# A change to a kernel

A Trainium2 kernel in Tile for eight cores. Each change is traced through the code before it is run; then its result is given, and at the end why.

## The inputs

From the reference program:

~~~python
kernel_name = 'mk_decoder_postln_d1_seqx_r4_b8bfa3'
~~~

The reference program's inputs, by name, type and shape, before any split over the cores:

~~~text
x: bfloat16 [4, 512, 256]
ctx_1024: bfloat16 [4, 512, 256]
L0_attn_w_q: bfloat16 [256, 256]
L0_attn_w_k: bfloat16 [256, 256]
L0_attn_w_v: bfloat16 [256, 256]
L0_attn_w_o: bfloat16 [256, 256]
L0_xattn_w_sim: bfloat16 [768]
L0_xattn_b_sim: bfloat16 [1]
L0_xattn_W_qv: bfloat16 [1024, 256]
L0_xattn_b_qv: bfloat16 [256]
L0_ffn_router_w: bfloat16 [160, 256]
L0_ffn_expert_bias: bfloat16 [160]
L0_ffn_w_gate: bfloat16 [160, 128, 256]
L0_ffn_w_down: bfloat16 [160, 256, 128]
L0_ffn_w_gate_shared: bfloat16 [128, 256]
L0_ffn_w_down_shared: bfloat16 [256, 128]
~~~

## The kernel

This version passes the check below.

~~~python
from contextlib import ExitStack
from concourse import bass, mybir
from concourse.libnrt import PhysicalAddress, get_dma_mask_from_physical, logical_to_physical_core_id
F32 = mybir.dt.float32
BF = mybir.dt.bfloat16
I32 = mybir.dt.int32
AF = mybir.ActivationFunctionType
OP = mybir.AluOpType
AX = mybir.AxisListType
P = 128
NE = 160
NCH = 10
EARLY = 3
KM = 28
KH = 64
CAP = 32
def input_shard_spec():
    return {
        "x": (("core_a", "core_b"), None, None),
        "ctx_1024": (("core_a", "core_b"), None, None),
    }
def kernel(tc, ins, outs):
    nc = tc.nc
    out = outs[0]
    x = ins["x"]
    ctx = ins["ctx_1024"]
    pid = nc.partition_id()
    half = pid % 2
    with (
        tc.tile_pool(name="const", bufs=1) as const,
        tc.tile_pool(name="wpool", bufs=1) as wpool,
        tc.tile_pool(name="work", bufs=2) as work,
        tc.tile_pool(name="dram", bufs=1, space=bass.MemoryType.DRAM) as dram,
        tc.tile_pool(name="mid", bufs=2) as mid,
        ExitStack() as ps_moe,
        ExitStack() as ps_front,
    ):
        psS = ps_front.enter_context(tc.tile_pool(name="psS", bufs=3, space=bass.MemoryType.PSUM))
        psA = ps_front.enter_context(tc.tile_pool(name="psA", bufs=2, space=bass.MemoryType.PSUM))
        def big():
            return psS.tile([P, 1024], F32, name="big")
        def acc():
            return psA.tile([P, 512], F32, name="acc")
        CH = 8192
        W = wpool.tile([P, NCH * CH], BF, name="W")
        class Arena:
            def __init__(self, lo, hi):
                self.off, self.hi = lo, hi
            def tile(self, shape, dt, parts=P):
                n = 1
                for d in shape:
                    n *= d
                ne = n * (2 if dt == F32 else 1)
                ne += ne % 2
                assert self.off + ne <= self.hi, (self.off, ne, self.hi)
                v = W[0:parts, self.off:self.off + ne]
                self.off += ne
                if dt == F32:
                    v = v.bitcast(F32)
                v = v[:, 0:n]
                if len(shape) == 2:
                    v = v.rearrange("p (a b) -> p a b", a=shape[0])
                elif len(shape) == 3:
                    v = v.rearrange("p (a b c) -> p a b c", a=shape[0], b=shape[1])
                elif len(shape) == 4:
                    v = v.rearrange("p (a b c d) -> p a b c d", a=shape[0], b=shape[1], c=shape[2])
                return v
        arA = Arena(9 * 4096, 14 * 4096)
        arX = Arena(14 * 4096, 18 * 4096)
        arR = Arena(18 * 4096, 20 * 4096)
        nc.scalar.preload_act_table_set("natural_log_exp_and_others")
        def after(a, b):
            tc.add_manual_dep(
                a.ins, b.ins.name,
                mybir.DependencyInfo(mybir.DependencyClass.Sync, mybir.DependencyReason.DATA), reason="order",
            )
        x_nat = arA.tile([4, 256], BF)
        xr = x[0, :, :].rearrange("(h p t) d -> p h t d", p=P, t=2)
        nc.sync.dma_start(out=x_nat[:, 0:2], in_=xr[:, 0])
        nc.scalar.dma_start(out=x_nat[:, 2:4], in_=xr[:, 1])
        def load_nat(q, name):
            t = arA.tile([2, 256], BF)
            q.dma_start(out=t[:], in_=ins[name][:, :].rearrange("(t p) d -> p t d", p=P))
            return t
        wk_n = load_nat(nc.sync, "L0_attn_w_k")
        wq_n = load_nat(nc.scalar, "L0_attn_w_q")
        wv_n = load_nat(nc.sync, "L0_attn_w_v")
        def load_wT(name, rows, kk=2, ar=None):
            t = ar.tile([kk, rows], BF) if ar else const.tile([P, kk, rows], BF, name=name + "T")
            nc.sync.dma_start_transpose(out=t[:], in_=ins[name][:, :])
            return t
        woT = load_wT("L0_attn_w_o", 256, ar=arX)
        cT = arX.tile([2, 512], BF)
        nc.sync.dma_start_transpose(out=cT[:], in_=ctx[0, :, :])
        rwT = load_wT("L0_ffn_router_w", NE, ar=arR)
        wgsT = load_wT("L0_ffn_w_gate_shared", P)
        wdsT = load_wT("L0_ffn_w_down_shared", 256, 1)
        c_nat = arX.tile([4, 256], BF)
        nc.scalar.dma_start(out=c_nat[:], in_=ctx[0, :, :].rearrange("(t p) d -> p t d", p=P))
        wqv = arX.tile([8, 256], BF)
        nc.scalar.dma_start(out=wqv[:], in_=ins["L0_xattn_W_qv"][:, :].rearrange("(t p) d -> p t d", p=P))
        ident = arR.tile([P], F32)
        nc.gpsimd.memset(ident[:], 0.0)
        nc.gpsimd.affine_select(
            out=ident[:], in_=ident[:], compare_op=OP.not_equal, fill=1.0,
            base=0, pattern=[[-1, P]], channel_multiplier=1,
        )
        identb = const.tile([P, P], BF, name="identb")
        nc.vector.tensor_copy(identb[:], ident[:])
        wkP = arA.tile([2, 16, 32], BF)
        wqP = arA.tile([2, 16, 32], BF)
        nc.vector.memset(wkP[:], 0.0)
        nc.vector.memset(wqP[:], 0.0)
        vA = arA.tile([4, 16, 17], BF)
        nc.gpsimd.memset(vA[:], 1.0)
        mps = [arA.tile([2, 4, 32], BF) for _ in range(2)]
        for m in mps:
            nc.gpsimd.memset(m[:], 0.0)
        ones_f = arR.tile([P], F32, 1)
        nc.gpsimd.memset(ones_f[:], 1.0)
        ones_b = arR.tile([P], BF, 1)
        nc.gpsimd.memset(ones_b[:], 1.0)
        epst = const.tile([P, 1], F32, name="epst")
        nc.vector.memset(epst[:], 1e-5)
        x1b = arX.tile([2, 257], BF)
        nc.gpsimd.memset(x1b[:], 1.0)
        onesP = const.tile([P, P], BF, name="onesP")
        nc.gpsimd.memset(onesP[:], 1.0)
        upper = const.tile([P, P], BF, name="upper")
        nc.gpsimd.memset(upper[:], 1.0)
        nc.gpsimd.affine_select(
            out=upper[:], in_=upper[:], compare_op=OP.is_gt, fill=0.0,
            base=0, pattern=[[1, P]], channel_multiplier=-1,
        )
        hot = const.tile([P, 2], BF, name="hot")
        nc.gpsimd.memset(hot[:], 0.0)
        kiota = const.tile([P, KH], BF, name="kiota")
        nc.gpsimd.iota(kiota[:], pattern=[[1, KH]], base=0, channel_multiplier=0, allow_small_or_imprecise_dtypes=True)
        eid = work.tile([P, 2], I32, name="eid", bufs=1)
        nc.gpsimd.iota(eid[:], pattern=[[P, 2]], base=0, channel_multiplier=1)
        elo = work.tile([P, 2], I32, name="elo", bufs=1)
        nc.vector.tensor_scalar(elo[:], eid[:], 15, None, op0=OP.bitwise_and)
        eidb = const.tile([P, 2, 2], BF, name="eidb")
        nc.vector.tensor_copy(eidb[:, 0, :], eid[:])
        nc.vector.tensor_copy(eidb[:, 1, :], elo[:])
        row16 = const.tile([P, 1], F32, name="row16")
        nc.vector.tensor_reduce(
            out=row16[:], in_=ident[:].rearrange("p (j c) -> p j c", c=32)[:, :, 16:17],
            axis=AX.XY, op=OP.add,
        )
        wsim_r = arR.tile([P], BF, 6)
        nc.gpsimd.dma_start(out=wsim_r[:], in_=ins["L0_xattn_w_sim"][:].rearrange("(t p) -> t p", p=P))
        bqv = arR.tile([2, 256], BF, 1)
        for r in range(2):
            nc.gpsimd.dma_start(out=bqv[:, r, :], in_=ins["L0_xattn_b_qv"][:].rearrange("(o d) -> o d", o=1))
        ebias = arR.tile([NE], BF, 1)
        nc.gpsimd.dma_start(out=ebias[:], in_=ins["L0_ffn_expert_bias"][:].rearrange("(o d) -> o d", o=1))
        bsim = const.tile([P, 1], BF, name="bsim")
        nc.gpsimd.dma_start(out=bsim[:], in_=ins["L0_xattn_b_sim"][:].rearrange("(o d) -> o d", o=1).to_broadcast([P, 1]))
        wg_all, wd_all = ins["L0_ffn_w_gate"], ins["L0_ffn_w_down"]
        def load_chunk(ch):
            e0 = ch * 16
            c0 = ch * CH
            ts = [nc.sync.dma_start_transpose(
                out=W[:, c0 + 4096:c0 + CH].rearrange("p (k n) -> p k n", k=2),
                in_=wg_all[e0:e0 + 16, :, :].rearrange("e i h -> (e i) h"),
            )]
            for t in range(2):
                ts.append(nc.sync.dma_start_transpose(
                    out=W[:, c0 + t * 2048:c0 + (t + 1) * 2048].rearrange("p (o n) -> p o n", o=1),
                    in_=wd_all[e0:e0 + 16, :, :].rearrange("e (h t) i -> t (e h) i", t=2)[t],
                ))
            return ts
        for ch in range(EARLY):
            load_chunk(ch)
        xT = arA.tile([2, 512], BF)
        def tr_bank(srcs):
            pt = acc()
            ptb = pt[:].bitcast(BF)
            for i, b in enumerate(srcs):
                nc.tensor.transpose(ptb[:, i * P:(i + 1) * P], b, identb[:])
            return ptb
        for hx in range(2):
            ptb = tr_bank([x_nat[:, 2 * hx + t, kk * P:(kk + 1) * P] for kk in range(2) for t in range(2)])
            nc.vector.tensor_copy(
                xT[:, :, hx * 256:(hx + 1) * 256], ptb[:, 0:512].rearrange("p (k c) -> p k c", k=2),
            )
        ptb = tr_bank([wk_n[:, t, kk * P:(kk + 1) * P] for kk in range(2) for t in range(2)])
        nc.scalar.copy(
            wkP[:, :, :, 0:16], ptb[:, 0:512].rearrange("p (k h e) -> p k h e", k=2, e=16),
        )
        ptb = tr_bank([wq_n[:, t, kk * P:(kk + 1) * P] for kk in range(2) for t in range(2)])
        nc.vector.tensor_scalar(
            wqP[:, :, :, 0:16], ptb[:, 0:512].rearrange("p (k h e) -> p k h e", k=2, e=16), 0.25, None, op0=OP.mult,
        )
        xTo = arA.tile([2, 256], BF)
        nc.vector.tensor_copy(xTo[:], xT[:, :, bass.ds(half * 256, 256)])
        wvT = arA.tile([2, 256], BF)
        ptb = tr_bank([wv_n[:, t, kk * P:(kk + 1) * P] for kk in range(2) for t in range(2)])
        nc.scalar.copy(wvT[:].rearrange("p a b -> p (a b)"), ptb[:, 0:512])
        kT = arA.tile([4, 512], BF)
        qT = arA.tile([4, 256], BF)
        def project(g2):
            pk = big()
            pq = acc()
            for gi in range(2):
                g = g2 * 2 + gi
                for kk in range(2):
                    nc.tensor.matmul(
                        pk[:, gi * 512:(gi + 1) * 512],
                        lhsT=wkP[:, kk, 4 * g:4 * g + 4, :].rearrange("p h e -> p (h e)"),
                        rhs=xT[:, kk, :], start=(kk == 0), stop=(kk == 1),
                    )
                nc.scalar.activation(
                    kT[:, g, :], pk[:, gi * 512:(gi + 1) * 512], AF.Identity, bias=row16[:],
                )
                for kk in range(2):
                    nc.tensor.matmul(
                        pq[:, gi * 256:(gi + 1) * 256],
                        lhsT=wqP[:, kk, 4 * g:4 * g + 4, :].rearrange("p h e -> p (h e)"),
                        rhs=xTo[:, kk, :], start=(kk == 0), stop=(kk == 1),
                    )
                nc.vector.tensor_copy(qT[:, g, :], pq[:, gi * 256:(gi + 1) * 256])
        project(0)
        x_own = arA.tile([2, 256], BF)
        nc.gpsimd.tensor_copy(x_own[:], x_nat[:, bass.ds(half * 2, 2), :])
        qTm = arA.tile([4, 256], BF)
        pTb = [arA.tile([2, 2, 2, 256], BF) for _ in range(3)]
        oc = arA.tile([2, 256], BF)
        ocT = arA.tile([2, 256], BF)
        hbuf = arX.tile([2, 256], F32)
        x1 = arX.tile([2, 256], F32)
        x1T = arX.tile([2, 256], BF)
        z = arX.tile([2, 256], BF)
        AT = arX.tile([4, 256], BF)
        mine = arR.tile([264], F32, 1)
        nc.gpsimd.memset(mine[:], 0.0)
        mrow = const.tile([P, 2], F32, name="mrow")
        nmr = const.tile([P, 2], F32, name="nmr")
        wsim = const.tile([P, 6], F32, name="wsim")
        ps = acc()
        psb = ps[:].bitcast(BF)
        nc.tensor.transpose(psb[:, 0:6], wsim_r[:], identb[0:6, 0:6])
        nc.vector.tensor_copy(wsim[:], psb[:, 0:6])
        wsimb = const.tile([P, 6], BF, name="wsimb")
        nc.vector.tensor_copy(wsimb[:], wsim[:])
        bsimf = const.tile([P, 1], F32, name="bsimf")
        nc.vector.tensor_copy(bsimf[:], bsim[:])
        def values():
            pv = big()
            for kt in range(4):
                for kk in range(2):
                    nc.tensor.matmul(
                        pv[:, kt * 256:(kt + 1) * 256], lhsT=xT[:, kk, kt * P:(kt + 1) * P],
                        rhs=wvT[:, kk, :], start=(kk == 0), stop=(kk == 1),
                    )
            nc.vector.tensor_copy(
                vA[:, :, :, 0:16], pv[:].rearrange("p (t h e) -> p t h e", t=4, e=16),
            )
        def transpose_rows(src, dst):
            ptb = tr_bank([src[:, qt, kk * P:(kk + 1) * P] for kk in range(2) for qt in range(2)])
            nc.vector.tensor_copy(dst[:].rearrange("p a b -> p (a b)"), ptb[:, 0:512])
        def ln_stats(h):
            n = len(h)
            mv = work.tile([P, n, 2], F32, name=f"mv{n}")
            rstd = work.tile([P, n], F32, name=f"rstd{n}")
            for it in range(n):
                st = work.tile([P, 6], F32, name="st")
                nc.vector.bn_stats(out=st[:], in_=h[it])
                nc.vector.bn_aggr(out=mv[:, it, :], in_=st[:])
            nc.scalar.activation(rstd[:], mv[:, :, 1], AF.Ln, bias=epst[:])
            nc.scalar.activation(rstd[:], rstd[:], AF.Exp, scale=-0.5)
            return mv, rstd
        def ln_out(eng, o, h, mv, rstd, it):
            eng.tensor_scalar(o, h, mv[:, it, 0:1], rstd[:, it:it + 1], op0=OP.subtract, op1=OP.mult)
        def attention(exact):
            qs = qTm
            po = []
            mxs = {}
            pTs = {}
            def max_step(n):
                g, qt, hp2 = n // 4, (n % 4) // 2, n % 2
                if g not in mxs:
                    mxs[g] = work.tile([P, 2, 4], F32, name="mx")
                s = big()
                for hh in range(2):
                    j = 2 * hp2 + hh
                    nc.tensor.matmul(
                        s[:, hh * 512:(hh + 1) * 512],
                        lhsT=qT[32 * j:32 * j + 32, g, qt * P:(qt + 1) * P],
                        rhs=kT[32 * j:32 * j + 32, g, :], start=True, stop=True,
                        tile_position=(32 * j, 0),
                    )
                nc.vector.tensor_reduce(
                    out=mxs[g][:, qt, 2 * hp2:2 * hp2 + 2], in_=s[:].rearrange("p (a b) -> p a b", a=2),
                    axis=AX.X, op=OP.max, negate=True,
                )
            def max_sample(g):
                mxs[g] = work.tile([P, 2, 4], F32, name="mx")
                for hp2 in range(2):
                    s = big()
                    sv = s[:].rearrange("p (h q k) -> p h q k", h=2, q=2)
                    for qt in range(2):
                        for hh in range(2):
                            j = 2 * hp2 + hh
                            nc.tensor.matmul(
                                sv[:, hh, qt, :],
                                lhsT=qT[32 * j:32 * j + 32, g, qt * P:(qt + 1) * P],
                                rhs=kT[32 * j:32 * j + 32, g, 0:256], start=True, stop=True,
                                tile_position=(32 * j, 0),
                            )
                    nc.vector.tensor_reduce(
                        out=mxs[g][:, :, 2 * hp2:2 * hp2 + 2].rearrange("p q h -> p h q"), in_=sv,
                        axis=AX.X, op=OP.max, negate=True,
                    )
            def max_done(g):
                mp = mps[g % 2]
                nc.vector.tensor_copy(mp[:, :, :, 16], mxs[g][:])
                for qt in range(2):
                    nc.tensor.matmul(
                        po[qt][:, 272:400], lhsT=mp[:, qt, :, :].rearrange("p a b -> p (a b)"),
                        rhs=identb[:], start=True, stop=True,
                    )
                    nc.vector.tensor_tensor(
                        out=qTm[:, g, qt * P:(qt + 1) * P], in0=po[qt][:, 272:400], in1=qT[:, g, qt * P:(qt + 1) * P],
                        op=OP.add,
                    )
            def soft_av(i):
                pT = pTs[i]
                for hh in range(2):
                    h = 2 * i + hh
                    for qt in range(2):
                        for kt in range(4):
                            nc.tensor.matmul(
                                po[qt][:, h * 17:(h + 1) * 17],
                                lhsT=pT[:, kt // 2, hh, kt % 2, qt * P:(qt + 1) * P],
                                rhs=vA[:, kt, h, :], start=(kt == 0), stop=(kt == 3),
                            )
            def soft_step(n):
                g, hp2, kp = n // 4, (n % 4) // 2, n % 2
                if kp == 0:
                    pTs[n // 2] = pTb[(n // 2) % 3]
                pT = pTs[n // 2]
                s = big()
                for ki in range(2):
                    for hh in range(2):
                        j = 2 * hp2 + hh
                        kt = 2 * kp + ki
                        nc.tensor.matmul(
                            s[:, hh * 512 + ki * 256:hh * 512 + (ki + 1) * 256],
                            lhsT=kT[32 * j:32 * j + 32, g, kt * P:(kt + 1) * P],
                            rhs=qs[32 * j:32 * j + 32, g, :], start=True, stop=True,
                            tile_position=(32 * j, 0),
                        )
                nc.scalar.activation(pT[:, kp].rearrange("p a b c -> p (a b c)"), s[:], AF.Exp)
                if kp == 1 and n > 1:
                    soft_av(n // 2 - 1)
            if exact:
                po.extend(acc() for _ in range(2))
                for n in range(5):
                    max_step(n)
                max_done(0)
                max_step(5)
                for n in range(16):
                    soft_step(n)
                    if n % 4 == 3 and n < 12:
                        max_done(n // 4 + 1)
                    if n + 6 < 16:
                        max_step(n + 6)
            else:
                max_sample(0)
                project(1)
                po.extend(acc() for _ in range(2))
                max_done(0)
                soft_step(0)
                max_sample(1)
                soft_step(1)
                values()
                max_done(1)
                for n in range(2, 16):
                    soft_step(n)
                    if n in (2, 3):
                        max_sample(n)
                        max_done(n)
            soft_av(7)
            for qt in range(2):
                pov = po[qt][:, 0:272].rearrange("p (h e) -> p h e", e=17)
                rs = work.tile([P, 16], F32, name="rs")
                nc.vector.reciprocal(rs[:], pov[:, :, 16])
                nc.vector.tensor_tensor(
                    out=oc[:, qt, :].rearrange("p (h e) -> p h e", e=16), in0=pov[:, :, 0:16],
                    in1=rs[:].unsqueeze(2).to_broadcast([P, 16, 16]), op=OP.mult,
                )
                if not exact:
                    nc.vector.tensor_scalar(okt[:, qt, :], rs[:], 1e-36, None, op0=OP.is_ge)
        def project_out(pw):
            transpose_rows(oc, ocT)
            for qt in range(2):
                for kk in range(2):
                    nc.tensor.matmul(
                        pw[:, qt * 256:(qt + 1) * 256], lhsT=ocT[:, kk, qt * P:(qt + 1) * P], rhs=woT[:, kk, :],
                        start=(kk == 0), stop=False,
                    )
                nc.tensor.matmul(
                    pw[:, qt * 256:(qt + 1) * 256], lhsT=identb[:], rhs=x_own[:, qt, :], start=False, stop=True,
                )
        def after_attention(pw, psim, pf):
            mv, rstd = ln_stats([pw[:, 0:256], pw[:, 256:512]])
            for qt in range(2):
                ln_out(nc.vector, x1b[:, qt, 0:256], pw[:, qt * 256:(qt + 1) * 256], mv, rstd, qt)
            nmean = work.tile([P, 2], F32, name="nmean")
            nc.vector.scalar_tensor_tensor(out=nmean[:], in0=mv[:, :, 0], scalar=-1.0, in1=rstd[:], op0=OP.mult, op1=OP.mult)
            for qt in range(2):
                nc.scalar.activation(
                    x1[:, qt, :], pw[:, qt * 256:(qt + 1) * 256], AF.Identity, scale=rstd[:, qt:qt + 1], bias=nmean[:, qt:qt + 1],
                )
            ptb = tr_bank([x1b[:, qt, kk * P:(kk + 1) * P] for kk in range(2) for qt in range(2)])
            nc.vector.tensor_scalar(
                z[:, 0, :], ptb[:, 0:256], wsim[:, 4:5], wsim[:, 2:3], op0=OP.mult, op1=OP.add,
            )
            nc.scalar.activation(z[:, 1, :], ptb[:, 256:512], AF.Identity, scale=wsim[:, 5:6], bias=wsim[:, 3:4])
            nc.vector.tensor_copy(x1T[:].rearrange("p a b -> p (a b)"), ptb[:, 0:512])
            pa = acc()
            for it in range(2):
                for kk in range(2):
                    nc.tensor.matmul(
                        psim[:, it * 512:(it + 1) * 512], lhsT=z[:, kk, it * P:(it + 1) * P], rhs=cT[:, kk, :],
                        start=(kk == 0), stop=(kk == 1),
                    )
            for it in range(2):
                for kk in range(2):
                    nc.tensor.matmul(
                        pa[:, it:it + 1], lhsT=x1T[:, kk, it * P:(it + 1) * P], rhs=wsimb[:, kk:kk + 1],
                        start=(kk == 0), stop=(kk == 1),
                    )
            for it in range(2):
                nc.vector.tensor_reduce(
                    out=nmr[:, it:it + 1], in_=psim[:, it * 512:(it + 1) * 512], axis=AX.X, op=OP.max, negate=True,
                )
            nc.vector.scalar_tensor_tensor(
                out=mrow[:], in0=pa[:, 0:2], scalar=bsimf[:], in1=nmr[:], op0=OP.add, op1=OP.subtract,
            )
            mm = work.tile([P, 1], F32, name="mm")
            nc.vector.tensor_tensor(out=mm[:], in0=mrow[:, 0:1], in1=mrow[:, 1:2], op=OP.max)
            pt = acc()
            nc.tensor.transpose(pt[0:1, 0:P], mm[:], ident[:])
            nc.vector.tensor_reduce(out=mine[:, 257:258], in_=pt[0:1, 0:P], axis=AX.X, op=OP.max)
            nc.tensor.matmul(pt[:, 256:257], lhsT=ones_f[:], rhs=mine[:, 257:258], start=True, stop=True)
            nloc = work.tile([P, 1], F32, name="nloc")
            nc.vector.tensor_scalar(nloc[:], pt[:, 256:257], -1.0, None, op0=OP.mult)
            u = work.tile([P, 2], BF, name="u")
            nc.scalar.activation(u[:], mrow[:], AF.Exp, bias=nloc[:])
            pv2 = acc()
            for it in range(2):
                nc.tensor.matmul(
                    pv2[0:1, 0:257], lhsT=u[:, it:it + 1], rhs=x1b[:, it, :], start=(it == 0), stop=(it == 1),
                )
            nc.vector.tensor_copy(mine[:, 0:257], pv2[0:1, 0:257])
        okt = const.tile([P, 2, 16], BF, name="okt")
        attention(False)
        pok = acc()
        nc.tensor.matmul(
            pok[0:1, 0:32], lhsT=onesP[:, 0:1], rhs=okt[:].rearrange("p a b -> p (a b)"), start=True, stop=True,
        )
        okc = const.tile([1, 1], F32, name="okc")
        nc.vector.tensor_reduce(out=okc[:], in_=pok[0:1, 0:32], axis=AX.X, op=OP.add)
        oki = const.tile([1, 1], I32, name="oki")
        nc.vector.tensor_copy(oki[:], okc[:])
        pw = big()
        project_out(pw)
        flag = nc.values_load(oki[0:1, 0:1], min_val=0, max_val=32 * P)
        with tc.If(flag < 32 * P, preferred_fallthrough_block=False):
            attention(True)
            project_out(pw)
        psim = big()
        pf = big()
        after_attention(pw, psim, pf)
        OHs = [const.tile([P, CAP, 2, NE // 2], BF, name=f"OH{hf}") for hf in range(2)]
        every = OHs[1][0:1].rearrange("p a b c -> p (a b c)").bitcast(F32)[:, 0:8 * 264].rearrange("p (r n) -> p r n", r=8)
        with tc.collective(replica_groups=[list(range(8))], shared_outs=[every], sems=1) as cc:
            (recv,) = cc.sems
            inc = cc.remote_dma_broadcast_einops(every, mine[:], remote_sem=recv, repeat="R p f -> S p R f")
            xw = cc.wait_inc(recv, inc, acquire=[every])
        hqT = arX.tile([2, 256], BF)
        xhT = arX.tile([2, 256], BF)
        xcT = arX.tile([2, 256], BF)
        feats = [x1T, hqT, xhT, xcT]
        def feat(it, f):
            for kk in range(2):
                nc.tensor.matmul(
                    pf[:, it * 256:(it + 1) * 256], lhsT=feats[f][:, kk, it * P:(it + 1) * P], rhs=wqv[:, 2 * f + kk, :],
                    start=False, stop=(f == 3 and kk == 1 and it == 1),
                )
        nc.tensor.matmul(pf[:, 0:512], lhsT=ones_b[:], rhs=bqv[:].rearrange("o r d -> o (r d)"), start=True, stop=False)
        for it in range(2):
            feat(it, 0)
        pr = arR.tile([2, 264], F32, 1)
        nc.vector.tensor_copy(pr[:], every[:, bass.ds((pid // 2) * 2, 2), :])
        ph = big()
        for kk in range(2):
            for r in range(2):
                nc.tensor.matmul(
                    ph[:, 4 + 2 * kk + r:5 + 2 * kk + r], lhsT=pr[:, r, kk * P:(kk + 1) * P], rhs=ones_f[:, 0:1],
                    start=True, stop=True,
                )
        nc.tensor.matmul(ph[:, 0:4], lhsT=ones_f[:], rhs=pr[:, :, 256:258], start=True, stop=True)
        sm = work.tile([P, 2, 2], F32, name="sm")
        nc.vector.tensor_copy(sm[:].rearrange("p a b -> p (a b)"), ph[:, 0:4])
        gm = work.tile([P, 1], F32, name="gm")
        nc.vector.tensor_tensor(out=gm[:], in0=sm[:, 0, 1:2], in1=sm[:, 1, 1:2], op=OP.max)
        wgt = work.tile([P, 2], F32, name="wgt")
        nc.vector.tensor_scalar(wgt[:], sm[:, :, 1], gm[:], None, op0=OP.subtract)
        nc.scalar.activation(wgt[:], wgt[:], AF.Exp)
        sw = work.tile([P, 2], F32, name="sw")
        tot = work.tile([P, 1], F32, name="tot")
        nc.vector.tensor_tensor(out=sw[:], in0=sm[:, :, 0], in1=wgt[:], op=OP.mult)
        nc.vector.tensor_reduce(out=tot[:], in_=sw[:], axis=AX.X, op=OP.add)
        nc.vector.reciprocal(tot[:], tot[:])
        hc = work.tile([P, 2], F32, name="hc")
        nc.vector.tensor_scalar(wgt[:], wgt[:], tot[:], None, op0=OP.mult)
        phv = ph[:, 4:8].rearrange("p (k r) -> p k r", r=2)
        nc.vector.tensor_scalar(hc[:], phv[:, :, 0], wgt[:, 0:1], None, op0=OP.mult)
        nc.vector.scalar_tensor_tensor(out=hc[:], in0=phv[:, :, 1], scalar=wgt[:, 1:2], in1=hc[:], op0=OP.mult, op1=OP.add)
        for it in range(2):
            A = arX.tile([512], BF)
            rsum = work.tile([P, 1], F32, name="rsum")
            nc.scalar.activation(A[:], psim[:, it * 512:(it + 1) * 512], AF.Exp, bias=nmr[:, it:it + 1], accum_out=rsum[:])
            rinv = work.tile([P, 1], F32, name="rinv")
            nc.vector.reciprocal(rinv[:], rsum[:])
            nc.vector.tensor_scalar(A[:], A[:], rinv[:], None, op0=OP.mult)
            ptb = tr_bank([A[:, jt * P:(jt + 1) * P] for jt in range(4)])
            nc.vector.tensor_copy(AT[:, :, it * P:(it + 1) * P], ptb[:, 0:512].rearrange("p (j c) -> p j c", j=4))
        for dh in range(2):
            pg = acc()
            for jt in range(4):
                nc.tensor.matmul(
                    pg[:, 0:256], lhsT=c_nat[:, jt, dh * P:(dh + 1) * P], rhs=AT[:, jt, :],
                    start=(jt == 0), stop=(jt == 3),
                )
            nc.scalar.copy(hqT[:, dh, :], pg[:, 0:256])
            nc.vector.tensor_tensor(out=xhT[:, dh, :], in0=pg[:, 0:256], in1=x1T[:, dh, :], op=OP.mult)
        x2 = arR.tile([2, 256], F32)
        for it in range(2):
            for f in (1, 2):
                feat(it, f)
        for dh in range(2):
            nc.vector.tensor_scalar(xcT[:, dh, :], x1T[:, dh, :], hc[:, dh:dh + 1], None, op0=OP.mult)
        h2 = hbuf
        for it in range(2):
            feat(it, 3)
        nc.vector.tensor_tensor(
            out=h2[:].rearrange("p a b -> p (a b)"), in0=pf[:, 0:512], in1=x1[:].rearrange("p a b -> p (a b)"), op=OP.add,
        )
        mv, rstd = ln_stats([h2[:, 0, :], h2[:, 1, :]])
        warm = work.tile([1, 4], F32, name="warm")
        nc.scalar.activation(warm[:, 0:1], rstd[0:1, 0:1], AF.Sigmoid)
        for it in range(2):
            ln_out(nc.vector, x2[:, it, :], h2[:, it, :], mv, rstd, it)
        x2b = const.tile([P, 2, 256], BF, name="x2b")
        nc.gpsimd.tensor_copy(x2b[:], x2[:])
        rwT_f = arR.tile([2, NE], F32)
        nc.gpsimd.tensor_copy(rwT_f[:], rwT[:])
        ebf = arR.tile([NE], F32, 1)
        nc.gpsimd.tensor_copy(ebf[:], ebias[:])
        x2Tf = arR.tile([2, 256], F32)
        x2T = const.tile([P, 2, 256], BF, name="x2T")
        pt = acc()
        for it in range(2):
            for kk in range(2):
                nc.tensor.transpose(pt[:, it * 256 + kk * P:it * 256 + (kk + 1) * P], x2[:, it, kk * P:(kk + 1) * P], ident[:])
        ptv = pt[:].rearrange("p (t k c) -> p t k c", t=2, k=2)
        for it in range(2):
            nc.vector.tensor_copy(x2Tf[:, :, it * P:(it + 1) * P], ptv[:, it])
        for it in range(2):
            nc.scalar.copy(x2T[:, :, it * P:(it + 1) * P], ptv[:, it])
        pls = [acc() for _ in range(2)]
        eneg = arR.tile([2, NE], F32)
        rep = arR.tile([2, NE], F32)
        maskb = const.tile([P, 2, NE], BF, name="maskb")
        for it in range(2):
            pl = pls[it]
            nc.tensor.matmul(pl[:, 0:NE], lhsT=ones_f[:], rhs=ebf[:], start=True, stop=False)
            for kk in range(2):
                nc.tensor.matmul(
                    pl[:, 0:NE], lhsT=x2Tf[:, kk, it * P:(it + 1) * P], rhs=rwT_f[:, kk, :],
                    start=False, stop=(kk == 1),
                )
            t8 = work.tile([P, 8], F32, name="t8")
            nc.vector.max(out=t8[:], in_=pl[:, 0:NE])
            nc.vector.match_replace(out=rep[:, it, :], in_to_replace=t8[:], in_values=pl[:, 0:NE], imm_value=-3.0e38)
            nc.vector.tensor_tensor(out=maskb[:, it, :], in0=rep[:, it, :], in1=pl[:, 0:NE], op=OP.not_equal)
            sgm = nc.scalar.activation(eneg[:, it, :], pl[:, 0:NE], AF.Sigmoid)
        after(nc.scalar.activation(warm[:, 1:3], eneg[0:1, :, 0], AF.Silu), sgm)
        pn = acc()
        for it in range(2):
            nc.tensor.matmul(pn[:, 0:NE], lhsT=onesP[:], rhs=maskb[:, it, :], start=(it == 0), stop=(it == 1))
        nc.tensor.matmul(pn[:, NE:2 * NE], lhsT=upper[:], rhs=maskb[:, 0, :], start=True, stop=True)
        nc.tensor.matmul(pn[:, 2 * NE:3 * NE], lhsT=onesP[:], rhs=maskb[:, 0, :], start=True, stop=False)
        pos_mm = nc.tensor.matmul(pn[:, 2 * NE:3 * NE], lhsT=upper[:], rhs=maskb[:, 1, :], start=False, stop=True)
        maskc = const.tile([P, 2, NE], BF, name="maskc")
        nc.vector.scalar_tensor_tensor(
            out=maskc[:], in0=pn[:, 0:NE].unsqueeze(1).to_broadcast([P, 2, NE]), scalar=float(CAP), in1=maskb[:],
            op0=OP.is_le, op1=OP.mult,
        )
        posm = maskc
        nc.vector.scalar_tensor_tensor(
            out=posm[:], in0=pn[:, NE:3 * NE].rearrange("p (a b) -> p a b", a=2), scalar=1.0, in1=maskc[:],
            op0=OP.add, op1=OP.mult,
        )
        def build(eng, hf, e0, e1):
            for sl in range(CAP):
                eng.tensor_scalar(
                    OHs[hf][:, sl, :, e0:e1], posm[:, :, hf * 80 + e0:hf * 80 + e1], float(sl + 1), None, op0=OP.is_equal,
                )
        build(nc.vector, 0, 0, 80)
        build(nc.gpsimd, 1, 0, 80)
        sg2 = const.tile([P, 2, NE], F32, name="sg2")
        nc.vector.tensor_tensor(out=sg2[:], in0=maskb[:], in1=eneg[:], op=OP.mult)
        ssum = work.tile([P, 2], F32, name="ssum")
        nc.vector.tensor_reduce(out=ssum[:], in_=sg2[:], axis=AX.X, op=OP.add)
        nc.vector.tensor_scalar(ssum[:], ssum[:], 1e-9, None, op0=OP.add)
        nc.vector.reciprocal(ssum[:], ssum[:])
        cb = const.tile([P, 2, NE], BF, name="cb")
        for it in range(2):
            nc.vector.tensor_scalar(cb[:, it, :], sg2[:, it, :], ssum[:, it:it + 1], 2.5, op0=OP.mult, op1=OP.mult)
        hl = {}
        def hot_count():
            p = bank()
            for it in range(2):
                nc.tensor.matmul(p[:, 0:1], lhsT=maskb[:, it, 0:P], rhs=onesP[:, 0:1], start=(it == 0), stop=(it == 1))
            for it in range(2):
                nc.tensor.matmul(p[0:32, 1:2], lhsT=maskb[:, it, P:NE], rhs=onesP[:, 0:1], start=(it == 0), stop=(it == 1))
            nc.vector.tensor_scalar(hot[:, 0:1], p[:, 0:1], float(CAP), None, op0=OP.is_gt)
            nc.vector.tensor_scalar(hot[0:32, 1:2], p[0:32, 1:2], float(CAP), None, op0=OP.is_gt)
        def hot_rank():
            p = bank()
            nc.tensor.matmul(p[:, 0:1], lhsT=upper[:], rhs=hot[:, 0:1], start=True, stop=True)
            nc.tensor.matmul(p[:, 1:2], lhsT=onesP[:], rhs=hot[:, 0:1], start=True, stop=False)
            nc.tensor.matmul(p[:, 1:2], lhsT=upper[:], rhs=hot[:, 1:2], start=False, stop=True)
            rank = work.tile([P, 2], F32, name="rank")
            nc.vector.tensor_copy(rank[:], p[:, 0:2])
            hotf = work.tile([P, 2], F32, name="hotf")
            nc.vector.tensor_copy(hotf[:], hot[:])
            Hb = const.tile([P, 2, KH], BF, name="Hb")
            for c in range(2):
                nc.vector.tensor_scalar(Hb[:, c, :], kiota[:], rank[:, c:c + 1], hotf[:, c:c + 1], op0=OP.is_equal, op1=OP.mult)
            pt = bank()
            ptb = pt[:].bitcast(BF)
            for it in range(2):
                nc.tensor.transpose(ptb[:, it * P:(it + 1) * P], cb[:, it, 0:P], identb[:])
                nc.tensor.transpose(ptb[0:32, (2 + it) * P:(3 + it) * P], cb[:, it, P:NE], identb[:])
            cwt = mid.tile([P, 512], BF, name="hT", bufs=3)
            cw = cwt[:].rearrange("p (a b) -> p a b", a=2)
            nc.vector.tensor_copy(cw[:, 0, :], ptb[:, 0:256])
            nc.vector.tensor_copy(cw[0:32, 1, :], ptb[0:32, 256:512])
            hl["H"] = (Hb, cw)
        hoff = const.tile([1, KH + 1], I32, name="hoff")
        nhf = const.tile([1, 1], F32, name="nhf")
        cd = dram.tile([KH, 256], BF, name="cd")
        def hot_list():
            Hb, cw = hl["H"]
            p = bank()
            for v in range(2):
                for c in range(2):
                    nc.tensor.matmul(
                        p[0:1, v * KH:(v + 1) * KH], lhsT=eidb[:, v, c:c + 1], rhs=Hb[:, c, :],
                        start=(c == 0), stop=(c == 1),
                    )
            nc.tensor.matmul(p[0:1, 2 * KH:2 * KH + 2], lhsT=onesP[:, 0:1], rhs=hot[:], start=True, stop=True)
            elo384 = work.tile([1, KH], F32, name="elo384", bufs=1)
            nc.vector.tensor_scalar(elo384[:], p[0:1, KH:2 * KH], -384.0, None, op0=OP.mult)
            nc.vector.scalar_tensor_tensor(
                out=hoff[:, 0:KH], in0=p[0:1, 0:KH], scalar=512.0, in1=elo384[:], op0=OP.mult, op1=OP.add,
            )
            nc.vector.tensor_reduce(out=nhf[:], in_=p[0:1, 2 * KH:2 * KH + 2], axis=AX.X, op=OP.add)
            nc.vector.tensor_scalar(hoff[:, KH:KH + 1], nhf[:], float(KM), None, op0=OP.max)
            pch = bank()
            nc.tensor.matmul(pch[0:KH, 0:256], lhsT=Hb[:, 0, :], rhs=cw[:, 0, :], start=True, stop=False)
            nc.tensor.matmul(pch[0:KH, 0:256], lhsT=Hb[0:32, 1, :], rhs=cw[0:32, 1, :], start=False, stop=True)
            cht = mid.tile([P, 512], BF, name="hT", bufs=3)
            chs = cht[0:KH, 0:256]
            nc.vector.tensor_copy(chs, pch[0:KH, 0:256])
            nc.gpsimd.dma_start(out=cd[:], in_=chs)
        ps_front.close()
        psM = ps_moe.enter_context(tc.tile_pool(name="psM", bufs=6, space=bass.MemoryType.PSUM))
        pspy = ps_moe.enter_context(tc.tile_pool(name="pspy", bufs=2, space=bass.MemoryType.PSUM))
        def bank():
            return psM.tile([P, 512], F32, name="bank")
        pwarm = bank()
        for _ in range(10):
            after(nc.tensor.matmul(
                pwarm[:], lhsT=identb[:], rhs=x2T[:].rearrange("p a b -> p (a b)"), start=True, stop=True,
            ), pos_mm)
        pys = [pspy.tile([P, 512], F32, name="py") for _ in range(2)]
        for it in range(2):
            nc.tensor.matmul(
                pys[it][:, 0:256], lhsT=ident[:], rhs=x2[:, it, :].rearrange("p (h t) -> p t h", t=2), start=True, stop=False,
            )
        pgs = bank()
        for kk in range(2):
            nc.tensor.matmul(pgs[:, 0:256], lhsT=wgsT[:, kk, :], rhs=x2T[:, kk, :], start=(kk == 0), stop=(kk == 1))
        hs = mid.tile([P, 512], BF, name="hT", bufs=3)
        after(nc.scalar.activation(hs[:, 0:256], pgs[:, 0:256], AF.Silu), sgm)
        for ch in range(EARLY, NCH):
            for t in load_chunk(ch):
                after(t, xw)
        def shared_down():
            for it in range(2):
                after(nc.tensor.matmul(
                    pys[it][:, 0:256], lhsT=hs[:, it * P:(it + 1) * P],
                    rhs=wdsT[:, 0, :].rearrange("p (h t) -> p t h", t=2), start=False, stop=False,
                ), st["gather"])
        def hot_rows(b, k0, k1):
            nc.gpsimd.dma_start(
                out=OHs[b][:].rearrange("p a b c -> p (a b c)")[:, 0:(k1 - k0) * 256],
                in_=cd[k0:k1, :].rearrange("e t -> (e t)").rearrange("(o n) -> o n", o=1).to_broadcast([P, (k1 - k0) * 256]),
            )
        NG = 10
        st = {}
        def stA(g):
            OH = OHs[g // 5]
            e0 = (g % 5) * 16
            Xg = mid.tile([P, 2, 16, CAP], BF, name="t2k", bufs=7)
            for hh in range(2):
                pX = bank()
                for it in range(2):
                    st["gather"] = nc.tensor.matmul(
                        pX[:], lhsT=x2b[:, it, hh * P:(hh + 1) * P], rhs=OH[:, :, it, e0:e0 + 16],
                        start=(it == 0), stop=(it == 1),
                    )
                nc.scalar.copy(Xg[:, hh].rearrange("p e s -> p s e"), pX[:].rearrange("p (s e) -> p s e", e=16))
            OW = mid.tile([P, 2, 16, CAP], BF, name="t2k", bufs=7)
            for it in range(2):
                nc.vector.tensor_tensor(
                    out=OW[:, it].rearrange("p e s -> p s e"), in0=OH[:, :, it, e0:e0 + 16],
                    in1=cb[:, it, g * 16:(g + 1) * 16].unsqueeze(1).to_broadcast([P, CAP, 16]), op=OP.mult,
                )
            st[g] = [Xg, OW]
        def stB(g):
            Xg, OW = st[g]
            pG = bank()
            for el in range(16):
                c0 = g * CH + 4096 + el * P
                for kk in range(2):
                    nc.tensor.matmul(
                        pG[:, el * CAP:(el + 1) * CAP], lhsT=W[:, c0 + kk * 2048:c0 + kk * 2048 + P],
                        rhs=Xg[:, kk, el, :], start=(kk == 0), stop=(kk == 1),
                    )
            hT = mid.tile([P, 512], BF, name="hT", bufs=3)
            nc.scalar.activation(hT[:], pG[:], AF.Silu)
            st[g] = [OW, hT]
        def stC(g):
            OW, hT = st[g]
            yd = mid.tile([P, 4, 256], BF, name="t2k", bufs=7)
            for h2 in range(2):
                pD = bank()
                for q in range(2):
                    for j in range(4):
                        el = (2 * h2 + q) * 4 + j
                        c0 = g * CH
                        nc.tensor.matmul(
                            pD[32 * j:32 * j + 32, q * 256:(q + 1) * 256], lhsT=hT[:, el * CAP:(el + 1) * CAP],
                            rhs=W[:, c0:c0 + 4096].rearrange("p (t n) -> p t n", t=2)[:, :, el * P:(el + 1) * P], start=True, stop=True, tile_position=(0, 32 * j),
                        )
                if h2 == 0:
                    nc.scalar.copy(yd[:, 0:2, :].rearrange("p a b -> p (a b)"), pD[:])
                else:
                    nc.vector.tensor_copy(yd[:, 2:4, :].rearrange("p a b -> p (a b)"), pD[:])
            S = mid.tile([P, 4, 256], BF, name="t2k", bufs=7)
            pS = bank()
            pSb = pS[:].bitcast(BF)
            for q in range(4):
                for it in range(2):
                    nc.tensor.transpose(
                        pSb[:, q * 256 + it * P:q * 256 + (it + 1) * P],
                        OW[:, it, 4 * q:4 * q + 4, :].rearrange("p e s -> p (e s)"), identb[:],
                    )
            nc.vector.tensor_copy(S[:].rearrange("p a b -> p (a b)"), pSb[:, 0:1024])
            st[g] = [yd, S]
        def stD(g):
            yd, S = st.pop(g)
            for q in range(4):
                for it in range(2):
                    nc.tensor.matmul(
                        pys[it][:, 0:256], lhsT=S[:, q, it * P:(it + 1) * P], rhs=yd[:, q, :],
                        start=False, stop=False,
                    )
        for i in range(NG + 3):
            if i < NG:
                stA(i)
            if i == 1:
                shared_down()
            if i == 2:
                hot_count()
            if i == 3:
                hot_rank()
            if i == 5:
                hot_list()
            if i == 8:
                hot_rows(0, 0, 20)
            if i == NG:
                hot_rows(1, 20, KM)
            if 0 <= i - 1 < NG:
                stB(i - 1)
            if 0 <= i - 2 < NG:
                stC(i - 2)
            if 0 <= i - 3 < NG:
                stD(i - 3)
        WHY = "one-hot sums of constant offsets, or 0"
        MAXO = (NCH - 1) * CH + 15 * P
        def down_of(og):
            return W[:, bass.ds(og, 4096)].rearrange("p (t n) -> p t n", t=2)[:, :, 0:P]
        hp = {}
        nhot = nc.values_load(
            hoff[0:1, KH:KH + 1], min_val=KM, max_val=KH, skip_runtime_bounds_check_because="a count of at most 62, at least KM",
        )
        def hot_gate(k):
            cbr, cb0 = OHs[k // 20][:].rearrange("p a b c -> p (a b c)"), (k % 20) * 256
            if k % 4 == 0:
                hp["offs"] = nc.values_load_multi_w_load_instructions(
                    hoff[0:1, k:k + 4], [mybir.EngineType.PE], min_val=0, max_val=MAXO,
                    skip_runtime_bounds_check_because=WHY,
                )[1]
            ogs = [hp["offs"][k % 4 + i] for i in range(2)]
            pgt = bank()
            for i in range(2):
                for kk in range(2):
                    nc.tensor.matmul(
                        pgt[:, i * 256:(i + 1) * 256], lhsT=W[:, 4096 + kk * 2048:][:, bass.ds(ogs[i], P)],
                        rhs=x2T[:, kk, :], start=(kk == 0), stop=(kk == 1),
                    )
            ht = mid.tile([P, 4, 256], BF, name="t2k", bufs=7)
            hv = ht[:].rearrange("p a b -> p (a b)")
            hp["silu"] = nc.scalar.activation(hv[:, 0:512], pgt[:], AF.Silu)
            nc.vector.tensor_tensor(out=hv[:, 512:1024], in0=hv[:, 0:512], in1=cbr[:, cb0:cb0 + 512], op=OP.mult)
            hp[k] = (hv[:, 512:1024], ogs)
        def hot_down(k):
            hw, ogs = hp.pop(k)
            last = k == KM - 2
            order = [(i, it) for it in range(2) for i in range(2)] if last else [(i, it) for i in range(2) for it in range(2)]
            for i, it in order:
                hp["last"] = nc.tensor.matmul(
                    pys[it][:, 0:256], lhsT=hw[:, i * 256 + it * P:i * 256 + (it + 1) * P],
                    rhs=down_of(ogs[i]), start=False, stop=(last and i == 1),
                )
        for k in range(0, KM + 4, 2):
            if k < KM:
                hot_gate(k)
            if k >= 4:
                hot_down(k - 4)
        after(nc.scalar.preload_act_table_set("natural_log_exp_and_others"), hp["silu"])
        with tc.If(nhot > KM, preferred_fallthrough_block=False):
            with tc.For_i(KM, nhot) as kr:
                hrow = mid.tile([P, 4, 256], BF, name="t2k", bufs=7)
                nc.scalar.dma_start(out=hrow[:, 0, :], in_=cd[bass.ds(kr, 1), :].to_broadcast([P, 256]))
                og = nc.values_load(
                    hoff[0:1, bass.ds(kr, 1)], engines=[mybir.EngineType.PE], min_val=0, max_val=MAXO,
                    skip_runtime_bounds_check_because=WHY,
                )
                pgt = bank()
                for kk in range(2):
                    mm0 = nc.tensor.matmul(
                        pgt[:, 0:256], lhsT=W[:, 4096 + kk * 2048:][:, bass.ds(og, P)], rhs=x2T[:, kk, :],
                        start=(kk == 0), stop=(kk == 1),
                    )
                    after(mm0, hp["last"])
                hsil = mid.tile([P, 512], BF, name="hT", bufs=3)
                nc.scalar.activation(hsil[:, 0:256], pgt[:, 0:256], AF.Silu)
                nc.vector.tensor_tensor(out=hsil[:, 256:512], in0=hsil[:, 0:256], in1=hrow[:, 0, :], op=OP.mult)
                pyh = bank()
                for it in range(2):
                    nc.tensor.matmul(
                        pyh[:, it * 256:(it + 1) * 256], lhsT=hsil[:, 256 + it * P:256 + (it + 1) * P],
                        rhs=down_of(og), start=True, stop=True,
                    )
                for it in range(2):
                    yh = hrow[:, 2:4, :].rearrange("p a b -> p (a b)").bitcast(F32)
                    nc.vector.tensor_copy(yh, pyh[:, it * 256:(it + 1) * 256])
                    nc.vector.tensor_tensor(out=pys[it][:, 0:256], in0=yh, in1=pys[it][:, 0:256], op=OP.add)
            nc.scalar.preload_act_table_set("natural_log_exp_and_others")
        yb = W[:, 8192:8704].rearrange("p (a b) -> p a b", a=2)
        for it in range(2):
            mv, rstd = ln_stats([pys[it][:, 0:256]])
            ln_out(
                nc.vector, yb[:, it, :].rearrange("p (h t) -> p t h", t=2),
                pys[it][:, 0:256].rearrange("p (t h) -> p t h", t=2), mv, rstd, 0,
            )
        yall = W[:, 0:7 * 512].rearrange("p (t r n) -> p t r n", t=2, r=7)
        with tc.collective(replica_groups=[list(range(8))], shared_outs=[yall], sems=2) as cc:
            for arm in tc.SwitchCoreId([mybir.EngineType.Pool]):
                rank = arm.logical % 8
                phys = [
                    logical_to_physical_core_id(arm.logical - rank + r, arm.node_id_4, trn_type="TRN2") for r in range(8)
                ]
                masks = [get_dma_mask_from_physical(phys[r], phys[0]) for r in range(8)]
                if rank == 0:
                    cc.wait_entry_barrier(synchronizes=[yall])
                for it in range(2):
                    if rank == 0:
                        cc.wait_inc(cc.sems[it], sum(m.bit_count() for m in masks[1:]), acquire=[yall[:, it]])
                    else:
                        pa = PhysicalAddress.from_phys(phys[0], node_id=arm.node_id_4)
                        cc.remote_dma(
                            yall[:, it, rank - 1, :], yb[:, it, :], remote_sem=cc.sems[it], pid=pa.pnc, routing_id=pa.rid,
                            dma_engine_mask=masks[rank],
                        )
        ov = out.rearrange("b (f p t) d -> t p (b f) d", f=2, p=P)
        nc.scalar.dma_start(out=out.rearrange("b (f p t) d -> p (b f) (t d)", f=2, p=P)[:, 0], in_=yb.rearrange("p a b -> p (a b)"))
        nc.sync.dma_start(out=ov[0][:, 1:8], in_=yall[:, 0])
        nc.scalar.dma_start(out=ov[1][:, 1:8], in_=yall[:, 1])
~~~

## The check

Each version is built for the chip and then run in the instruction-level simulator with its race detector on. The run must end, and the outputs must be finite and agree with the reference within bounds. A version can fail by a data race, a semaphore race, a deadlock, NaN or inf, wrong values, a read of memory that it has not written, or a refusal by the build. The simulator fills memory that was never written with NaN and refuses most reads of bytes that still belong to an earlier tile. Tile gives a tile its slot at its first write; tiles of one tag take their slots in the order in which the code first writes them, while other ready work may be reordered; a deadlock over slots is found when the kernel is built.

## Change 1, to the kernel above

~~~diff
--- before.py
+++ after.py
@@ -14,6 +14,7 @@
 KM = 28
 KH = 64
 CAP = 32
+NK = 64
 def input_shard_spec():
     return {
         "x": (("core_a", "core_b"), None, None),
@@ -281,7 +282,7 @@
             def max_step(n):
                 g, qt, hp2 = n // 4, (n % 4) // 2, n % 2
                 if g not in mxs:
-                    mxs[g] = work.tile([P, 2, 4], F32, name="mx")
+                    mxs[g] = work.tile([P, 2, 4], F32, name="mx")[:]
                 s = big()
                 for hh in range(2):
                     j = 2 * hp2 + hh
@@ -295,27 +296,30 @@
                     out=mxs[g][:, qt, 2 * hp2:2 * hp2 + 2], in_=s[:].rearrange("p (a b) -> p a b", a=2),
                     axis=AX.X, op=OP.max, negate=True,
                 )
-            def max_sample(g):
-                mxs[g] = work.tile([P, 2, 4], F32, name="mx")
+            def max_sample(gp):
+                mx = work.tile([P, 2, 2, 4], F32, name="mx2")
                 for hp2 in range(2):
                     s = big()
-                    sv = s[:].rearrange("p (h q k) -> p h q k", h=2, q=2)
-                    for qt in range(2):
-                        for hh in range(2):
-                            j = 2 * hp2 + hh
-                            nc.tensor.matmul(
-                                sv[:, hh, qt, :],
-                                lhsT=qT[32 * j:32 * j + 32, g, qt * P:(qt + 1) * P],
-                                rhs=kT[32 * j:32 * j + 32, g, 0:256], start=True, stop=True,
-                                tile_position=(32 * j, 0),
-                            )
+                    sv = s[:].rearrange("p (h n) -> p h n", h=2)[:, :, 0:4 * NK].rearrange("p h (c k) -> p h c k", k=NK)
+                    for gi in range(2):
+                        for qt in range(2):
+                            for hh in range(2):
+                                j = 2 * hp2 + hh
+                                nc.tensor.matmul(
+                                    sv[:, hh, 2 * gi + qt, :],
+                                    lhsT=qT[32 * j:32 * j + 32, 2 * gp + gi, qt * P:(qt + 1) * P],
+                                    rhs=kT[32 * j:32 * j + 32, 2 * gp + gi, 0:NK], start=True, stop=True,
+                                    tile_position=(32 * j, 0),
+                                )
                     nc.vector.tensor_reduce(
-                        out=mxs[g][:, :, 2 * hp2:2 * hp2 + 2].rearrange("p q h -> p h q"), in_=sv,
+                        out=mx[:].rearrange("p g q h -> p h (g q)")[:, 2 * hp2:2 * hp2 + 2, :], in_=sv,
                         axis=AX.X, op=OP.max, negate=True,
                     )
+                for gi in range(2):
+                    mxs[2 * gp + gi] = mx[:, gi]
             def max_done(g):
                 mp = mps[g % 2]
-                nc.vector.tensor_copy(mp[:, :, :, 16], mxs[g][:])
+                nc.vector.tensor_copy(mp[:, :, :, 16], mxs[g])
                 for qt in range(2):
                     nc.tensor.matmul(
                         po[qt][:, 272:400], lhsT=mp[:, qt, :, :].rearrange("p a b -> p (a b)"),
@@ -369,19 +373,18 @@
                         max_step(n + 6)
             else:
                 max_sample(0)
-                project(1)
                 po.extend(acc() for _ in range(2))
                 max_done(0)
                 soft_step(0)
+                soft_step(1)
+                project(1)
+                max_done(1)
+                values()
                 max_sample(1)
-                soft_step(1)
-                values()
-                max_done(1)
                 for n in range(2, 16):
                     soft_step(n)
-                    if n in (2, 3):
-                        max_sample(n)
-                        max_done(n)
+                    if n in (3, 5):
+                        max_done((n + 1) // 2)
             soft_av(7)
             for qt in range(2):
                 pov = po[qt][:, 0:272].rearrange("p (h e) -> p h e", e=17)
~~~

### Trace

1. The diff, hunk by hunk.
 - Hunk 1 adds `NK = 64`, a Python constant.
 - Hunk 2: `max_step` stores an access pattern (`[:]`) of the "mx" tile in `mxs[g]`.
 - Hunk 3: `max_sample(gp)` covers two groups. It touches a new pool tag "mx2" in `work`, two `big()` tiles, `kT` columns 0:64 instead of 0:256, and `mxs[2*gp]` and `mxs[2*gp+1]`. `max_done` drops its `[:]`.
 - Hunk 4: the non-exact sequence is reordered. `project(1)` moves from before `po.extend(...)` to after `max_done(0)`, `soft_step(0)` and `soft_step(1)`. `max_done(1)` and `values()` swap, and `max_sample(1)` follows them. The loop calls `max_done` at n = 3 and n = 5. It touches tags "big" (psS, 3 slots) and "acc" (psA, 2 slots), and `qT`, `kT`, `qTm`, `mps`.

2. `NK` and the type of `mxs[g]`. Could one branch store a tile and the other a pattern? `max_step` now stores `work.tile(...)[:]`, and `max_sample` stores `mx[:, gi]`, shape [128, 2, 4]. `max_done` reads `mxs[g]` as [128, 2, 4] into `mp[:, :, :, 16]`, which is also [128, 2, 4]. `max_step` still indexes `mxs[g][:, qt, 2*hp2:2*hp2+2]`, which a pattern allows. The types agree in both branches.

3. `max_sample` shapes. `s` is [128, 1024] fp32, 4 KiB, two banks. `"p (h n) -> p h n"` with h = 2 gives 512 columns per h, so h is the bank. The slice 0:4*64 = 0:256 becomes c = 4, k = 64. For gi = 0, qt = 0 the write goes to columns 0:64. For gi = 1, qt = 1 it goes to 192:256. The reduce input is [128, 2, 4, 64]. Its output is `"p g q h -> p h (g q)"`: g has stride 8 and q stride 4, so they merge into one dimension of 4 with stride 4, giving [128, 2, 4] after the h slice. Input and output shapes match, and one PSUM input on VectorE is legal.

4. Do two row tiles now meet in one bank? For hp2 = 0, hh = 0 has j = 0 and hh = 1 has j = 1, so `tile_position` is (0, 0) and (32, 0). The hh index selects the bank, so row tile 0 writes only bank 0 of `s` and row tile 1 only bank 1. The Trainium skill's PSUM page says that writes from different row tiles must not share a bank at the same time; `sv[:, hh, 2 * gi + qt, :]` keeps them apart. Every matmul there is a complete group (`start=True, stop=True`), so a cleared bit costs no later accumulation.

5. Are the groups projected before they are sampled? `project(g2)` computes g = 2*g2 + gi. `project(0)`, traced before `attention`, fills groups 0 and 1. `max_sample(0)` reads groups 0 and 1, so `project(1)` is not needed for it. `max_sample(1)` reads groups 2 and 3 and is traced after `project(1)`. Every read has its writer ahead of it in program order.

6. Are the shifts applied in time? `soft_step(n)` reads `qTm[:, n//4]`. Steps 0 to 3 need `max_done(0)`, called first. Steps 4 to 7 need `max_done(1)`, called before the loop. At n = 3, (3+1)//2 = 2, before step 8. At n = 5, 6//2 = 3, before step 12. `values()` precedes `soft_av(0)`, which first runs at n = 3. Program order is right for the data.

7. The sampled maximum now uses 64 keys, not 256. Could the result go wrong? A sample maximum is at most the true maximum, so each softmax sum stays at or above roughly one. A large sum makes `rs` fall below 1e-36, so `okt` is 0, `flag < 32 * P` holds, and `attention(True)` recomputes. Normalisation cancels the shift otherwise. The guard closes this for values, as long as no exponential overflows.

8. PSUM slots of tag "acc". The pool is `tc.tile_pool(name="psA", bufs=2, ...)`, and every `acc()` returns `psA.tile([P, 512], F32, name="acc")`, so all share two slots. Who holds them when `project(1)` runs now? The new order is `po.extend(acc() for _ in range(2))`, then `max_done(0)`.
 - `max_done(0)`, qt = 0: the matmul into `po[0][:, 272:400]` is the first write of `po[0]`, which takes slot A once the earlier acc tile there is released.
 - qt = 1: the first write of `po[1]` takes slot B.
 - `soft_step(0)` and `soft_step(1)` use only `big()`.
 - `project(1)`: `pq = acc()`, whose first write is the matmul into `pq[:, 0:256]`. It needs a third "acc" slot, and there are two.

9. Can `po[0]` or `po[1]` be released before that write? `po[qt]` is written by `max_done(1..3)` and by `soft_av(0..7)`, and is last read after `soft_av(7)` by `nc.vector.reciprocal(rs[:], pov[:, :, 16])` and the `tensor_tensor` into `oc`. Neither slot is free until that end.

10. Does that end depend on `pq`? `nc.vector.tensor_copy(qT[:, g, :], pq[...])` in `project(1)` writes `qT` for g = 2 and 3. `max_sample(1)` reads it, and `max_done(2)` adds it into `qTm[:, 2]`. `soft_step(8)` reads that, and `soft_av(4)` writes `po` from its result. So `po`'s release waits for `soft_av(7)`, which waits for `qT`, which waits for `pq`, which waits for a release of `po`. The cycle is closed.

11. Could reordering save it, with `pq` first written ahead of `po`? Tiles of one tag are first written in code order, and the code writes `po[0]` and `po[1]` in `max_done(0)` before `pq`. In the unchanged order `project(1)` came before `max_done(0)`: `pq` took a slot, was copied out by VectorE, and was released before `po` needed both. The move removes exactly that.

12. Remaining places. `pk = big()` in `project(1)` rotates through three psS slots, each freed by an activation or a reduce; its second half too is read by `kT`'s activation with no need of "acc". Tag "mx2" has two slots and exactly two tiles, 64 bytes per partition each, so no wait arises. `mps[g % 2]` is reused by groups 2 and 3 with tracked dependencies. The exact branch has no `acc()` between `po` and the end.

13. Weighing. Steps 2 to 7 and 12 close. Steps 8 to 11 show a third "acc" tile requested while two live accumulators hold both slots and depend on it. This holds on every schedule and is met while the kernel is built, before any value is computed. The forecast is a slot deadlock found by the build.

Verdict before the run: it deadlocks (chance of passing: 3 in 100).

### Result

The version deadlocked.

~~~text
concourse.bass_interp.DeadlockException: Deadlock detected!
Tile acc_285 (needed by I-289, InstMatmult from kernel.py::219) is waiting for a slot of tag 'acc' (without tag= or offset=, a tile's tag is its name) of pool 'psA' (bufs=2); all of that tag's slots are held by acc_265, acc_266.
If the tiles on a line above must be live at the same time, raise bufs= for their tag or give some of them another tag.
Core 0, ins I-290, InstMatmult from kernel.py::219 deadlocked waiting for instruction I-289, InstMatmult from kernel.py::219 to start in instruction I-290
Core 0, ins I-291, InstTensorCopy from kernel.py::224 deadlocked waiting for instruction I-290, InstMatmult from kernel.py::219 to complete in instruction I-291
Core 0, ins I-295, InstMatmult from kernel.py::219 deadlocked waiting for instruction I-291, InstTensorCopy from kernel.py::224 to complete in instruction I-295
Core 0, ins I-296, InstMatmult from kernel.py::219 deadlocked waiting for instruction I-291, InstTensorCopy from kernel.py::224 to complete in instruction I-296
Core 0, ins I-296, InstMatmult from kernel.py::219 deadlocked waiting for instruction I-295, InstMatmult from kernel.py::219 to start in instruction I-296
Core 0, ins I-297, InstTensorCopy from kernel.py::224 deadlocked waiting for instruction I-296, InstMatmult from kernel.py::219 to complete in instruction I-297
Core 0, ins I-297, InstTensorCopy from kernel.py::224 deadlocked waiting for instruction I-291, InstTensorCopy from kernel.py::224 to start in instruction I-297
Core 0, ins I-315, InstMatmult from kernel.py::308 deadlocked waiting for instruction I-291, InstTensorCopy from kernel.py::224 to complete in instruction I-315
Core 0, ins I-316, InstMatmult from kernel.py::308 deadlocked waiting for instruction I-291, InstTensorCopy from kernel.py::224 to complete in instruction I-316
Core 0, ins I-316, InstMatmult from kernel.py::308 deadlocked waiting for instruction I-315, InstMatmult from /op
~~~

## Trying a fix

Steps 8 to 11 found this fault. The waiting `acc_285`, needed by I-289 at line 219, is `pq` in the moved `project(1)`; holders `acc_265` and `acc_266` are `po[0]` and `po[1]`. Allocating `pq` with `big()` breaks the cycle and keeps the new order, two-group sampling and slot counts.

~~~diff
--- before.py
+++ after.py
@@ -204,5 +204,5 @@
         def project(g2):
             pk = big()
-            pq = acc()
+            pq = big()
             for gi in range(2):
                 g = g2 * 2 + gi
~~~

`pq` now waits only for psS slots, and those are freed by exponentials, reduces and copies that need nothing from `project(1)`. `pk` and `pq` hold two of three slots at most; the third rotates. `pq[:, 0:512]` fits one bank of the wider tile and its other bank is never read. PSUM still totals eight banks. A value fault hidden by the deadlock is possible, but steps 3 to 7 hold. Chance of passing: 92 in 100.

The patched version passed the check.

The run confirms that `project(1)` can stay behind `max_done(0)` once `pq` leaves the "acc" slots, and that no second fault showed in this check; the patched version was not run on a chip. The patch cures the cycle. Its price is a two-bank psS slot for `pq`, half of it unused, in both `project` calls. Calling `project(1)` before `max_done(0)`, as the kernel did before the change, should also remove the cycle, but it takes back the move.

## Why change 1 failed

The deciding rule is printed in the check: tiles of one tag are first written in code order. `po[0]` and `po[1]` therefore come before the moved `pq`, and `bufs=2` leaves it no slot. Before the change, `project(1)` stood ahead of `po.extend`, so `pq` got its slot first, and its release after the copies into `qT` waited for neither accumulator.

On a chip. The build stops while the instructions are being ordered, so no program exists and nothing reaches a chip.

The trace in hindsight. The forecast was right, and for the right cause. Steps 8 to 10 decided it, and step 11 correctly ruled out rescue by reordering. The patched version keeps the whole new order, the 64-key sample, the "mx2" tag and the later `max_done` calls, and none of these made the check fail for the tested inputs. Whether those inputs ever enter `attention(True)`, on which step 7 leans, no run shows.

To carry over. When a call that allocates from a tag is moved past long-lived tiles of the same tag, count the slots held at its first write. Then check whether releasing them depends on the moved call's own result.
